# A change to a kernel

A Trainium2 kernel in raw Bass. Each change is traced through the code before it is run; then its result is given, and at the end why.

## The inputs

From the reference program:

~~~python
kernel_name = 'mk_seq_postln_d1_jaxref_r8_3d1109'
~~~

The reference program's inputs, by name, type and shape:

~~~text
L0_attn_x: float32 [4, 256, 256]
L0_attn_w_in: float32 [1280, 256]
L0_attn_w_out: float32 [256, 256]
L0_ffn_gate_w: float32 [64, 256]
L0_ffn_experts_w1: float32 [64, 176, 256]
L0_ffn_experts_w2: float32 [64, 256, 176]
L0_ffn_shared_gate_up: float32 [704, 256]
L0_ffn_shared_down: float32 [256, 352]
~~~

## The kernel

This version passes the check below.

~~~python
from contextlib import ExitStack
import concourse.bass as bass
from concourse import mybir
P = 128
F32 = mybir.dt.float32
BF16 = mybir.dt.bfloat16
U32 = mybir.dt.uint32
I32 = mybir.dt.int32
ALU = mybir.AluOpType
ACT = mybir.ActivationFunctionType
AX_X = mybir.AxisListType.X
B, S, D = 4, 256, 256
T = B * S
TT = T // P
TB = S // P
DC = D // P
HEADS, HD, CHUNK = 16, 16, 64
E, I, K = 64, 176, 6
IH = I // 2
SI = 2 * I
SM = [128, 128, 96]
UNITS = [(n, 0, T // 2) for n in range(3)] + [(n, 2 * S, 3 * S) for n in range(3)] + [(n, 3 * S, T) for n in range(3)]
RMS_EPS, LN_EPS = 1.1920928955078125e-07, 1e-5
W = DC * S
LANE = 2 * HEADS
PMIN, PMAX = 1e-6, 1e6
XC, XV, XI, XW = D, D + E, D + E + 8, D + E + 16
TOP = 2 * E * P
MISS = 8192.0
BIG = 3.0e38
U = 8
UP = U // 2
WP = 12
GROUPS = [1, 1] + [2] * 13 + [1] * 4
IA, IB = P, I - P
ODD = 64
HP = 2 * P + P
G = 4
LAG = 4
C_ID, C_TRI, C_ONE = 0, 128, 256
C_BASE = 384
C_OWN = C_BASE + E
C_IDS = C_OWN + E
C_HS = C_IDS + TT * 8
C_HX = C_HS + DC * LANE
C_TWO, C_EPS, C_RMS = C_HX + 2 * P, C_HX + 2 * P + 1, C_HX + 2 * P + 2
C_END = C_HX + 2 * P + 4
KQ, KK, KV, KA, KG = 0, 1, 2, 3, 4
BK, BV, BA, BG = 1, 2, 3, 4
QIN = (0, 6, 7, 4)
QOUT = (0, 6, 7, 0)
def build(nc, x_tok, x_t, w_in, w_out, gate, w1, w2, gu, down, const, out):
    rows_dram = nc.dram_tensor("slot_rows", [E * P, XW], F32).ap()
    part_dram = nc.dram_tensor("part_rows", [T * K, D], F32).ap()
    with ExitStack() as ctx:
        def sb(name, shape, dt=F32):
            return ctx.enter_context(nc.sbuf_tensor(name, shape, dt))
        def sem(name):
            return ctx.enter_context(nc.semaphore(name))
        bank = [ctx.enter_context(nc.psum_tensor(f"bank{i}", [P, 512], F32)) for i in range(8)]
        cst = sb("cst", [P, C_END])
        xtok = sb("xtok", [P, TT, D])
        xT = sb("xT", [P, B, DC, S])
        win = sb("win", [P, 5, DC, D])
        wout = sb("wout", [P, DC, D])
        gatew = sb("gatew", [P, DC, E])
        guw = sb("guw", [P, DC, 2 * SI])
        downw = sb("downw", [P, 3, D])
        tri = sb("tri", [P, P], BF16)
        ones = sb("ones", [P, P], BF16)
        shared_mem = sb("shared_mem", [P, 18 * W])
        (av0, av1, kk0, kk1, vv0, vv1, gg0, gg1, og0, og1, pref, wk, st, yT) = [
            shared_mem[:, i * W:(i + 1) * W] for i in range(14)]
        qn = [shared_mem[:, (14 + b) * W:(15 + b) * W] for b in range(B)]
        av, kk, vv, gg, og = (av0, av1), (kk0, kk1), (vv0, vv1), (gg0, gg1), (og0, og1)
        sq = (kk1, vv1, gg1, og1)
        xgT, hT, ysb = [shared_mem[:, i * U * D:(i + 1) * U * D].rearrange("p (u d) -> p u d", u=UP if i < 2 else U)
                        for i in range(3)]
        heads = sb("heads", [P, W])
        msq = sb("msq", [P, S])
        rsq = sb("rsq", [P, S])
        res = sb("res", [P, TB, D])
        bst = sb("bst", [P, TB, 6])
        mv = sb("mv", [P, TB, 2])
        rstd = sb("rstd", [P, TB])
        x1 = sb("x1", [P, TT, XW])
        base = sb("base", [P, TT, D])
        x1T = sb("x1T", [P, DC, T])
        top = sb("top", [P, TB, 8])
        ntop = sb("ntop", [P, TB])
        left = sb("left", [P, TB, E])
        lg = sb("lg", [P, TB, E])
        mask = sb("mask", [P, TT, E], BF16)
        ex = sb("ex", [P, TB, E])
        den = sb("den", [P, TB])
        fits = sb("fits", [P, TT, E])
        place_v = sb("place_v", [P, TB, E])
        slot = sb("slot", [P, TT * K], U32)
        sg = [sb(f"sg{i}", [P, 512]) for i in range(2)]
        hsh = sb("hsh", [P, 3, T])
        w1s = sb("w1s", [P, WP - 4, 2 * DC * I])
        w2s = sb("w2s", [P, WP - 4, 3 * D])
        N1, N2 = 2 * DC * I, 3 * D
        inner = hsh[:].rearrange("p n t -> p (n t)")
        spare = [xT[:].rearrange("p b c s -> p (b c s)"), win[:].rearrange("p k c n -> p (k c n)"),
                 inner[:, 0:N1 + N2], inner[:, N1 + N2:2 * (N1 + N2)]]
        w1r = [w1s[:, u, :] for u in range(WP - 4)] + [m[:, 0:N1] for m in spare]
        w2r = [w2s[:, u, :] for u in range(WP - 4)] + [m[:, N1:N1 + N2] for m in spare]
        TD = TT * D
        parts = [xtok[:].rearrange("p t d -> p (t d)"), xT[:].rearrange("p b c s -> p (b c s)"),
                 win[:].rearrange("p k c n -> p (k c n)")[:, 0:TD], hsh[:].rearrange("p n t -> p (n t)")[:, 0:TD],
                 shared_mem[:, 3 * U * D:3 * U * D + TD]]
        parts.append(parts[0])
        xg = sb("xg", [P, U, XW])
        same = sb("same", [P, G, 8])
        found = sb("found", [P, G])
        wts = sb("wts", [P, E])
        rid = sb("rid", [P, E], U32)
        fmv = sb("fmv", [P, TT, 2])
        fstd = sb("fstd", [P, TT])
        fshift = sb("fshift", [P, TT])
        cnt = sb("cnt", [P, E])
        meta = sb("meta", [1, 1], I32)
        over_w = sb("over_w", [P, TT, E])
        over_z = sb("over_z", [P, TT * K], U32)
        over_f = sb("over_f", [P, TT, K])
        ident = cst[:, C_ID:C_ID + P]
        x_loaded = [sem(f"x_loaded{b}") for b in range(B)]
        k_loaded = [sem(f"k_loaded{i}") for i in range(5)]
        loaded = [sem(f"loaded{i}") for i in range(7)]
        LX, LWOUT, LGATE, LGU, LDN, LCST, LDN2 = range(7)
        warm = sem("warm")
        zero_ready = sem("zero_ready")
        rows_zeroed = sem("rows_zeroed")
        tri_ready = sem("tri_ready")
        q_ready = sem("q_ready")
        q_squared = sem("q_squared")
        q_copied = sem("q_copied")
        sumsq_ready = sem("sumsq_ready")
        msq_ready = sem("msq_ready")
        rsq_ready = sem("rsq_ready")
        qscale_ready = sem("qscale_ready")
        qn_ready = sem("qn_ready")
        proj_ready = sem("proj_ready")
        evac = sem("evac")
        kv_ready = sem("kv_ready")
        gated_q_ready = sem("gated_q_ready")
        gated_v_ready = sem("gated_v_ready")
        y_ready = sem("y_ready")
        attn_ready = sem("attn_ready")
        attn_used = sem("attn_used")
        var_ready = sem("var_ready")
        rstd_ready = sem("rstd_ready")
        x1_ready = sem("x1_ready")
        x1t_ready = sem("x1t_ready")
        x1t_copied = sem("x1t_copied")
        logit_ready = sem("logit_ready")
        logit_copied = sem("logit_copied")
        ntop_ready = sem("ntop_ready")
        exp_ready = sem("exp_ready")
        mask_ready = sem("mask_ready")
        rank_ready = sem("rank_ready")
        rank_used = sem("rank_used")
        slot_ready = sem("slot_ready")
        scattered = sem("scattered")
        last_scattered = [sem(f"last_scattered{k}") for k in range(6)]
        sh_gu_ready = sem("sh_gu_ready")
        sh_silu_ready = sem("sh_silu_ready")
        sh_h_ready = sem("sh_h_ready")
        sh_y_ready = sem("sh_y_ready")
        sh_y_used = sem("sh_y_used")
        cnt_ready = sem("cnt_ready")
        meta_ready = sem("meta_ready")
        w_ready = [sem(f"w_ready{u}") for u in range(WP)]
        xg_ready = [sem(f"xg_ready{u}") for u in range(UP)]
        put = [sem(f"put{u}") for u in range(U)]
        found_ready = sem("found_ready")
        xt_ready = sem("xt_ready")
        xt_copied = sem("xt_copied")
        h_ready = sem("h_ready")
        silu_ready = sem("silu_ready")
        ymm_ready = sem("ymm_ready")
        y_copied = sem("y_copied")
        routed_done = sem("routed_done")
        over_zero = sem("over_zero")
        over_zidx = sem("over_zidx")
        over_loaded = sem("over_loaded")
        over_h = sem("over_h")
        over_silu = sem("over_silu")
        over_ymm = sem("over_ymm")
        over_added = sem("over_added")
        over_step = sem("over_step")
        sp_turn = sem("sp_turn")
        parts_loaded = [sem(f"parts_loaded{i}") for i in range(7)]
        parts_used = sem("parts_used")
        fvar_ready = sem("fvar_ready")
        fstd_ready = sem("fstd_ready")
        scale_ready = sem("scale_ready")
        fin_ready = sem("fin_ready")
        fin_last = sem("fin_last")
        out_stored = sem("out_stored")
        dstep = sem("dstep")
        block = ctx.enter_context(nc.Block())
        @block.sync
        def _(sp):
            for kind in (KQ, KA, KK, KV, KG):
                sp.dma_start(win[:, kind], w_in[kind].rearrange("p (c n) -> p c n", c=DC)).then_inc(k_loaded[kind], 16)
                if kind == KQ:
                    sp.dma_start(cst[:], const).then_inc(loaded[LCST], 16)
            sp.dma_start(wout[:], w_out.rearrange("(c p) n -> p c n", p=P)).then_inc(loaded[LWOUT], 16)
            sp.dma_start(xtok[:], x_tok.rearrange("(t p) d -> p t d", p=P)).then_inc(loaded[LX], 16)
            sp.dma_start(gatew[:], gate.rearrange("(c p) n -> p c n", p=P)).then_inc(loaded[LGATE], 16)
            sp.wait_ge(zero_ready, 1)
            sp.dma_start(rows_dram.rearrange("(p n u) w -> p n (u w)", p=P, u=U),
                         xg[:].rearrange("p u w -> p (u w)")[:, None, :].broadcast_to([P, E // U, U * XW])
                         ).then_inc(rows_zeroed, 16)
            sp.dma_start(guw[:], gu.rearrange("(c p) n -> p c n", p=P)).then_inc(loaded[LGU], 16)
            sp.dma_start(downw[:, 0:2, :], down[0:2 * P].rearrange("(c p) n -> p c n", p=P)).then_inc(loaded[LDN], 16)
            sp.dma_start(downw[0:SM[2], 2, :], down[2 * P:SI]).then_inc(loaded[LDN2], 16)
            def load_weights(j):
                sp.dma_start(w1r[j % WP], w1[j * P:(j + 1) * P, :]).then_inc(w_ready[j % WP], 16)
                sp.dma_start(w2r[j % WP], w2[j * P:(j + 1) * P, :]).then_inc(w_ready[j % WP], 16)
            def load_rows(j):
                u = 2 * j % U
                sp.dma_start(xg[:, u:u + 2, :], rows_dram[2 * j * P:2 * (j + 1) * P, :].rearrange("(n p) w -> p n w", p=P)
                             ).then_inc(xg_ready[j % UP], 16)
            for j in range(WP - 2):
                if j == WP - 4:
                    sp.wait_ge(proj_ready, 4 * B)
                load_weights(j)
            sp.wait_ge(scattered, 16 * (TT - TB) * K)
            for j in range(UP):
                if 2 * j < K:
                    for k in range(2 * j, 2 * j + 2):
                        sp.wait_ge(last_scattered[k], 16 * TB)
                load_rows(j)
            for j in range(UP, E // 2):
                sp.wait_ge(xt_ready, j - UP + 1)
                sp.wait_ge(found_ready, (2 * (j - UP) + 1) // G + 1)
                load_rows(j)
                if WP - 2 <= j + 2 < E // 2:
                    if j + 2 < WP:
                        sp.wait_ge(sh_y_used, TT)
                    else:
                        sp.wait_ge(ymm_ready, j + 2 - WP + 1)
                    load_weights(j + 2)
            sp.wait_ge(meta_ready, 1)
            over = sp.value_load(meta[0:1, 0:1], min_val=0, max_val=1)
            with sp.If(over > 0):
                sp.wait_ge(ymm_ready, E // 2)
                with sp.Fori(0, E // 2) as n:
                    sp.dma_start(w1r[0], w1[bass.ds(n * P, P), :]).then_inc(over_loaded, 16)
                    sp.dma_start(w2r[0], w2[bass.ds(n * P, P), :]).then_inc(over_loaded, 16)
                    sp.wait_ge(over_ymm, 2 * TT * n + 2 * TT)
                    sp.sem_inc(sp_turn, 1)
                sp.wait_ge(routed_done, 1)
            rows = part_dram.rearrange("(k p t) d -> k p (t d)", k=K, p=P)
            for k in range(K):
                if k == 0:
                    for e in range(E - K - U + 1, E - K + 1):
                        sp.wait_ge(put[e % U], 16 * (e // U + 1))
                else:
                    sp.wait_ge(put[(E - K + k) % U], 16 * ((E - K + k) // U + 1))
                if k == K - 1:
                    sp.wait_ge(parts_used, 1)
                for h in range(2 if k == K - 1 else 1):
                    n = TD // 2 if k == K - 1 else TD
                    sp.dma_start(parts[k][:, h * n:(h + 1) * n], rows[k][:, h * n:(h + 1) * n]
                                 ).then_inc(parts_loaded[k + h], 16)
            for t in range(TT):
                if t < TT - 1:
                    sp.wait_ge(fin_ready, t + 1)
                else:
                    sp.wait_ge(fin_last, 1)
                sp.dma_start(out[t * P:(t + 1) * P, :], base[:, t, :]).then_inc(out_stored, 16)
            sp.wait_ge(out_stored, 16 * TT)
        @block.gpsimd
        def _(pool):
            nc.gpsimd.memset(xg[:], 0.0).then_inc(zero_ready, 1)
            def gates(b):
                i = b % 2
                pool.wait_ge(evac, 5 * b + 3)
                nc.gpsimd.tensor_tensor(kk[i], kk[i], vv[i], ALU.mult).then_inc(kv_ready, 1)
                pool.wait_ge(evac, 5 * b + 5)
                nc.gpsimd.tensor_tensor(og[i], og[i], vv[i], ALU.mult).then_inc(gated_v_ready, 1)
                pool.wait_ge(qn_ready, b + 1)
                nc.gpsimd.tensor_tensor(gg[i], gg[i], qn[b], ALU.mult).then_inc(gated_q_ready, 1)
            def spread(t, k, done):
                n = t * K + k
                nc.gpsimd.indirect_dma_start(rows_dram, bass.IndirectOffsetOnAxis(ap=slot[:, n:n + 1], axis=0),
                                             x1[:, t, :], None, bounds_check=E * P - 1, oob_is_err=False
                                             ).then_inc(done, 16)
            gates(0)
            gates(1)
            pool.wait_ge(rows_zeroed, 16)
            for t in range(TT - TB):
                pool.wait_ge(slot_ready, t // TB + 1)
                for k in range(K):
                    spread(t, k, scattered)
            pool.wait_ge(slot_ready, B)
            for k in range(K):
                for t in range(TT - TB, TT):
                    spread(t, k, last_scattered[k])
            def put_rows(e):
                pool.wait_ge(found_ready, e // G + 1)
                pool.wait_ge(y_copied, e + 1)
                nc.gpsimd.indirect_dma_start(part_dram, bass.IndirectOffsetOnAxis(ap=rid[:, e:e + 1], axis=0),
                                             ysb[:, e % U, :], None, bounds_check=T * K - 1, oob_is_err=False
                                             ).then_inc(put[e % U], 16)
            for e in range(E):
                put_rows(e)
            for u in range(U):
                pool.wait_ge(put[u], 16 * (E // U))
            pool.wait_ge(meta_ready, 1)
            over = pool.value_load(meta[0:1, 0:1], min_val=0, max_val=1)
            with pool.If(over > 0):
                pool.wait_ge(over_zidx, 5)
                nc.gpsimd.memset(ysb[:, 0, :], 0.0).then_inc(over_zero, 1)
                pool.wait_ge(over_zero, 1)
                for n in range(TT * K):
                    nc.gpsimd.indirect_dma_start(part_dram, bass.IndirectOffsetOnAxis(ap=over_z[:, n:n + 1], axis=0),
                                                 ysb[:, 0, :], None, bounds_check=T * K - 1, oob_is_err=False
                                                 ).then_inc(over_step, 16)
                pool.wait_ge(over_step, 16 * TT * K)
                pool.wait_ge(over_added, E * (TT + 1))
            pool.sem_inc(routed_done, 1)
        @block.scalar
        def _(act):
            for b in range(B):
                act.dma_start(xT[:, b], x_t[b].rearrange("p (c t) -> p c t", c=DC)).then_inc(x_loaded[b], 16)
            act.wait_ge(warm, 1)
            nc.scalar.activation(fstd[:, 0:1], fstd[:, 1:2], ACT.Sqrt)
            for b in range(B):
                act.wait_ge(q_copied, b + 1)
                nc.scalar.activation(sq[b], qn[b], ACT.Square).then_inc(q_squared, 1)
            act.wait_ge(loaded[LCST], 16)
            act.wait_ge(sumsq_ready, B)
            nc.scalar.activation(msq[:], bank[5][:, 0:S], ACT.Sqrt, bias=cst[:, C_RMS:C_RMS + 1]).then_inc(msq_ready, 1)
            def keep_a(b):
                if b >= 2:
                    act.wait_ge(y_ready, b - 1)
                act.wait_ge(proj_ready, 4 * b + 1)
                nc.scalar.activation(av[b % 2][:], bank[BA][:], ACT.Sigmoid, bias=cst[:, C_TWO:C_TWO + 1]).then_inc(evac, 1)
            def keep_k(b):
                act.wait_ge(proj_ready, 4 * b + 2)
                nc.scalar.activation(kk[b % 2][:], bank[BK][:], ACT.Tanh).then_inc(evac, 1)
            def keep_v(b):
                act.wait_ge(proj_ready, 4 * b + 3)
                nc.scalar.activation(vv[b % 2][:], bank[BV][:], ACT.Copy).then_inc(evac, 1)
            def keep_g(b):
                act.wait_ge(proj_ready, 4 * b + 4)
                nc.scalar.activation(gg[b % 2][:], bank[BG][:], ACT.Sigmoid).then_inc(evac, 1)
                nc.scalar.activation(og[b % 2][:], bank[BG][:], ACT.Sigmoid, scale=-1.0).then_inc(evac, 1)
            def root(b):
                act.wait_ge(var_ready, b + 1)
                if b > 0:
                    act.wait_ge(x1_ready, b)
                nc.scalar.activation(rstd[:], mv[:, :, 1], ACT.Sqrt, bias=cst[:, C_EPS:C_EPS + 1]).then_inc(rstd_ready, 1)
            def keep_x1t(b):
                act.wait_ge(x1t_ready, b + 1)
                nc.scalar.activation(x1T[:, :, b * S:(b + 1) * S],
                                     bank[6][:].rearrange("p (c t) -> p c t", c=DC), ACT.Copy).then_inc(x1t_copied, 1)
            def power(b):
                act.wait_ge(ntop_ready, b + 1)
                if b > 0:
                    act.wait_ge(slot_ready, b)
                for i in range(TB):
                    nc.scalar.activation(ex[:, i, :], lg[:, i, :], ACT.Exp,
                                         bias=ntop[:, i:i + 1]).then_inc(exp_ready, 1)
            def shared_gate(n):
                m = SM[n % 3]
                act.wait_ge(sh_gu_ready, 2 * n + 1)
                if n >= 2:
                    act.wait_ge(sh_h_ready, n - 1)
                w = UNITS[n][2] - UNITS[n][1]
                nc.scalar.activation(sg[n % 2][0:m, 0:w], bank[1 + n % 2][0:m, 0:w], ACT.Silu).then_inc(sh_silu_ready, 1)
            keep_a(0)
            keep_k(0)
            keep_v(0)
            keep_g(0)
            keep_a(1)
            keep_k(1)
            root(0)
            keep_v(1)
            keep_g(1)
            keep_x1t(0)
            power(0)
            keep_a(2)
            keep_k(2)
            keep_v(2)
            keep_g(2)
            keep_a(3)
            root(1)
            keep_k(3)
            keep_v(3)
            keep_x1t(1)
            power(1)
            keep_g(3)
            shared_gate(0)
            root(2)
            shared_gate(1)
            keep_x1t(2)
            power(2)
            shared_gate(2)
            shared_gate(3)
            shared_gate(4)
            root(3)
            shared_gate(5)
            keep_x1t(3)
            power(3)
            for n in range(6, 9):
                shared_gate(n)
            def silu(j):
                act.wait_ge(h_ready, j + 1)
                if j >= UP:
                    act.wait_ge(ymm_ready, j - UP + 1)
                nc.scalar.activation(hT[:, j % UP, 0:HP], bank[2 + j % 2][:, 0:HP], ACT.Silu).then_inc(silu_ready, 1)
            def weigh_y(e):
                act.wait_ge(found_ready, e // G + 1)
                if e >= U:
                    act.wait_ge(put[e % U], 16 * (e // U))
                act.wait_ge(ymm_ready, e // 2 + 1)
                nc.scalar.activation(ysb[:, e % U, :], bank[4 + e % 4][:, 0:D], ACT.Copy,
                                     scale=wts[:, e:e + 1]).then_inc(y_copied, 1)
            firsts = [sum(GROUPS[:g]) for g in range(len(GROUPS) + 1)]
            for s in range(1, len(GROUPS) + 2):
                if s <= len(GROUPS):
                    for j in range(firsts[s - 1], firsts[s]):
                        silu(j)
                if s >= 2:
                    for e in range(2 * firsts[s - 2], 2 * firsts[s - 1]):
                        weigh_y(e)
            act.wait_ge(meta_ready, 1)
            over = act.value_load(meta[0:1, 0:1], min_val=0, max_val=1)
            with act.If(over > 0):
                with act.Fori(0, E // 2) as n:
                    for i in range(2):
                        for t in range(TT):
                            act.wait_ge(over_h, 2 * TT * n + i * TT + t + 1)
                            nc.scalar.activation(hT[:, 0, 0:HP], bank[2][:, 0:HP], ACT.Silu).then_inc(over_silu, 1)
            def root_f(g):
                act.wait_ge(fvar_ready, g + 1)
                nc.scalar.activation(fstd[:, g * TB:(g + 1) * TB], fmv[:, g * TB:(g + 1) * TB, 1], ACT.Sqrt,
                                     bias=cst[:, C_EPS:C_EPS + 1]).then_inc(fstd_ready, 1)
            def scale_f(t):
                act.wait_ge(scale_ready, t // TB + 1)
                nc.scalar.activation(base[:, t, :], base[:, t, :], ACT.Identity, bias=fshift[:, t:t + 1],
                                     scale=fstd[:, t:t + 1]).then_inc(fin_ready, 1)
            for g in range(TT // TB):
                root_f(g)
                if g > 0:
                    scale_f(TB * g - 2)
                    scale_f(TB * g - 1)
            scale_f(TT - 2)
        @block.tensor
        def _(pe):
            mm, tp = nc.tensor.matmul, nc.tensor.transpose
            def project(out, kind, b):
                for c2 in range(DC):
                    for c in range(DC):
                        last = mm(out[:, c2 * S:(c2 + 1) * S], win[:, kind, c, c2 * P:(c2 + 1) * P],
                                  xT[:, b, c, :], start=(c == 0), stop=(c == DC - 1))
                return last
            def sum_squares(b):
                pe.wait_ge(q_squared, b + 1)
                for c in range(DC):
                    last = mm(bank[5][b * LANE:(b + 1) * LANE, 0:S],
                              cst[:, C_HS + c * LANE:C_HS + (c + 1) * LANE],
                              sq[b][:, c * S:(c + 1) * S], start=(c == 0), stop=(c == DC - 1))
                last.then_inc(sumsq_ready, 1)
            def spread_scale(b):
                r = slice(b * LANE, (b + 1) * LANE)
                for c in range(DC):
                    last = mm(bank[QOUT[b]][:, c * S:(c + 1) * S], cst[r, C_HX + c * P:C_HX + (c + 1) * P],
                              rsq[r, :], start=True, stop=True)
                last.then_inc(qscale_ready, 1)
            def kind(b, bk, k, done):
                if b == 0:
                    pe.wait_ge(k_loaded[k], 16)
                else:
                    pe.wait_ge(evac, 5 * (b - 1) + done)
                project(bank[bk], k, b).then_inc(proj_ready, 1)
            A_KIND, K_KIND, V_KIND, G_KIND = (BA, KA, 1), (BK, KK, 2), (BV, KV, 3), (BG, KG, 5)
            def attend(b):
                pe.wait_ge(y_ready, b + 1)
                if b == 0:
                    pe.wait_ge(loaded[LWOUT], 16)
                    pe.wait_ge(qn_ready, 3)
                else:
                    pe.wait_ge(attn_used, b)
                for i in range(TB):
                    for c in range(DC):
                        last = mm(bank[7][:, i * D:(i + 1) * D], yT[:, c * S + i * P:c * S + (i + 1) * P],
                                  wout[:, c, :], start=(c == 0), stop=(c == DC - 1))
                last.then_inc(attn_ready, 1)
            def turn_x1(b):
                pe.wait_ge(x1_ready, b + 1)
                if b > 0:
                    pe.wait_ge(x1t_copied, b)
                for i in range(TB):
                    for c in range(DC):
                        last = tp(bank[6][:, c * S + i * P:c * S + (i + 1) * P],
                                  x1[:, b * TB + i, c * P:(c + 1) * P], ident)
                last.then_inc(x1t_ready, 1)
            def logits(b):
                pe.wait_ge(x1t_copied, b + 1)
                if b == 0:
                    pe.wait_ge(loaded[LGATE], 16)
                    pe.wait_ge(msq_ready, 1)
                else:
                    pe.wait_ge(logit_copied, b)
                for i in range(TB):
                    for c in range(DC):
                        last = mm(bank[5][:, i * E:(i + 1) * E], x1T[:, c, b * S + i * P:b * S + (i + 1) * P],
                                  gatew[:, c, :], start=(c == 0), stop=(c == DC - 1))
                last.then_inc(logit_ready, 1)
            def ranks(b):
                pe.wait_ge(mask_ready, b + 1)
                if b == 0:
                    pe.wait_ge(tri_ready, 2)
                else:
                    pe.wait_ge(rank_used, b)
                for i in range(TB):
                    tile = b * TB + i
                    o = bank[0][:, i * E:(i + 1) * E]
                    last = mm(o, tri[:], mask[:, tile, :], start=True, stop=(tile == 0))
                    for k in range(tile):
                        last = mm(o, ones[:], mask[:, k, :], start=False, stop=(k == tile - 1))
                last.then_inc(rank_ready, 1)
            def shared_up(u, part):
                n, t0, t1 = UNITS[u]
                m = SM[n]
                if part == 0:
                    if u == 0:
                        pe.wait_ge(loaded[LGU], 16)
                        pe.wait_ge(evac, 5 * (B - 1) + 2)
                    if u == 1:
                        pe.wait_ge(evac, 5 * B)
                    pe.wait_ge(x1t_copied, t1 // S)
                    if u >= 2:
                        pe.wait_ge(sh_h_ready, u - 1)
                col = part * SI + n * P
                for c in range(DC):
                    last = mm(bank[1 + 2 * part + u % 2][0:m, 0:t1 - t0], guw[:, c, col:col + m], x1T[:, c, t0:t1],
                              start=(c == 0), stop=(c == DC - 1))
                last.then_inc(sh_gu_ready, 1)
            def shared_both(u):
                shared_up(u, 0)
                shared_up(u, 1)
            def shared_down(t):
                if t == 0:
                    pe.wait_ge(loaded[LDN], 16)
                    pe.wait_ge(loaded[LDN2], 16)
                    pe.wait_ge(attn_used, B)
                    pe.wait_ge(x1t_copied, B)
                pe.wait_ge(sh_h_ready, 3 if t < 4 else 6 if t < 6 else 9)
                if t >= 2:
                    pe.wait_ge(sh_y_used, t - 1)
                for n, m in enumerate(SM):
                    last = mm(bank[6 + t % 2][:, 0:D], hsh[0:m, n, t * P:(t + 1) * P], downw[0:m, n, :],
                              start=(n == 0), stop=(n == 2))
                last.then_inc(sh_y_ready, 1)
            pe.wait_ge(k_loaded[KQ], 16)
            for b in range(B):
                pe.wait_ge(x_loaded[b], 16)
                project(bank[QIN[b]], KQ, b).then_inc(q_ready, 1)
            pe.wait_ge(loaded[LCST], 16)
            for b in range(B - 1):
                sum_squares(b)
            kind(0, *A_KIND)
            sum_squares(B - 1)
            kind(0, *K_KIND)
            kind(0, *V_KIND)
            pe.wait_ge(q_copied, B)
            kind(0, *G_KIND)
            pe.wait_ge(rsq_ready, 1)
            for b in range(B - 1):
                spread_scale(b)
            kind(1, *A_KIND)
            kind(1, *K_KIND)
            pe.wait_ge(qn_ready, 1)
            spread_scale(B - 1)
            attend(0)
            kind(1, *V_KIND)
            kind(1, *G_KIND)
            turn_x1(0)
            logits(0)
            kind(2, *A_KIND)
            ranks(0)
            kind(2, *K_KIND)
            kind(2, *V_KIND)
            kind(2, *G_KIND)
            kind(3, *A_KIND)
            attend(1)
            kind(3, *K_KIND)
            kind(3, *V_KIND)
            turn_x1(1)
            logits(1)
            kind(3, *G_KIND)
            ranks(1)
            shared_both(0)
            attend(2)
            shared_both(1)
            turn_x1(2)
            logits(2)
            shared_up(2, 0)
            ranks(2)
            shared_up(2, 1)
            shared_both(3)
            attend(3)
            shared_both(4)
            shared_both(5)
            turn_x1(3)
            logits(3)
            shared_down(0)
            shared_down(1)
            ranks(3)
            for u in range(6, 9):
                shared_both(u)
            for t in range(2, TT):
                shared_down(t)
            pe.wait_ge(rank_used, B)
            for k in range(TT):
                last = mm(bank[5][:, 0:E], ones[:], mask[:, k, :], start=(k == 0), stop=(k == TT - 1))
            last.then_inc(cnt_ready, 1)
            def turn_x(j):
                pe.wait_ge(xg_ready[j % UP], 16 * (j // UP + 1))
                if j >= 2:
                    pe.wait_ge(xt_copied, j - 1)
                for i in range(2):
                    for c in range(DC):
                        last = tp(bank[j % 2][:, i * D + c * P:i * D + (c + 1) * P],
                                  xg[:, (2 * j + i) % U, c * P:(c + 1) * P], ident)
                last.then_inc(xt_ready, 1)
            def up_first(j):
                pe.wait_ge(w_ready[j % WP], 32 * (j // WP + 1))
                if j >= 2:
                    pe.wait_ge(silu_ready, j - 1)
                if j == 0:
                    pe.wait_ge(meta_ready, 1)
                    pe.wait_ge(sh_h_ready, 9)
                pe.wait_ge(xt_copied, j + 1)
                for i in range(2):
                    for c in range(DC):
                        w = (i * DC + c) * I
                        mm(bank[2 + j % 2][:, i * P:(i + 1) * P], w1r[j % WP][:, w:w + IA],
                           xgT[:, j % UP, i * D + c * P:i * D + (c + 1) * P], start=(c == 0), stop=(c == DC - 1))
            def up_rest(j):
                for c in range(DC):
                    for i in range(2):
                        w = (i * DC + c) * I
                        last = mm(bank[2 + j % 2][i * ODD:i * ODD + IB, 2 * P:3 * P], w1r[j % WP][:, w + IA:w + I],
                                  xgT[:, j % UP, i * D + c * P:i * D + (c + 1) * P], start=(c == 0), stop=(c == DC - 1))
                last.then_inc(h_ready, 1)
            def down_first(j):
                pe.wait_ge(silu_ready, j + 1)
                for i in range(2):
                    mm(bank[4 + (2 * j + i) % 4][:, 0:D], hT[:, j % UP, i * P:(i + 1) * P], w2r[j % WP][:, i * D:(i + 1) * D],
                       start=True, stop=False)
            def down_rest(j):
                for i in range(2):
                    r = slice(i * ODD, i * ODD + IB)
                    last = mm(bank[4 + (2 * j + i) % 4][:, 0:D], hT[r, j % UP, 2 * P:3 * P], w2r[j % WP][r, 2 * D:3 * D],
                              start=False, stop=True)
                last.then_inc(ymm_ready, 1)
            firsts = [sum(GROUPS[:g]) for g in range(len(GROUPS) + 1)]
            pairs = [range(firsts[g], firsts[g + 1]) for g in range(len(GROUPS))]
            for s in range(len(GROUPS) + 2):
                if s < len(GROUPS) and s != 1:
                    for j in pairs[s]:
                        turn_x(j)
                if 1 <= s <= len(GROUPS):
                    for j in pairs[s - 1]:
                        up_first(j)
                if s >= 2:
                    if s == 3:
                        pe.wait_ge(sh_y_used, TT)
                    if s >= 4:
                        pe.wait_ge(y_copied, 2 * firsts[s - 1] - 4)
                    for j in pairs[s - 2]:
                        down_first(j)
                if 1 <= s <= len(GROUPS):
                    for j in pairs[s - 1]:
                        up_rest(j)
                if s >= 2:
                    for j in pairs[s - 2]:
                        down_rest(j)
                if s == 1:
                    turn_x(1)
            over = pe.value_load(meta[0:1, 0:1], min_val=0, max_val=1)
            with pe.If(over > 0):
                pe.wait_ge(y_copied, E)
                with pe.Fori(0, E // 2) as n:
                    pe.wait_ge(over_loaded, 32 * n + 32)
                    for i in range(2):
                        r = slice(i * ODD, i * ODD + IB)
                        for t in range(TT):
                            for c in range(DC):
                                mm(bank[2][:, i * P:(i + 1) * P], w1r[0][:, (i * DC + c) * I:(i * DC + c) * I + IA],
                                   x1T[:, c, t * P:(t + 1) * P], start=(c == 0), stop=(c == DC - 1))
                            for c in range(DC):
                                last = mm(bank[2][r, 2 * P:3 * P], w1r[0][:, (i * DC + c) * I + IA:(i * DC + c + 1) * I],
                                          x1T[:, c, t * P:(t + 1) * P], start=(c == 0), stop=(c == DC - 1))
                            last.then_inc(over_h, 1)
                            pe.wait_ge(over_silu, 2 * TT * n + i * TT + t + 1)
                            pe.wait_ge(over_added, 2 * (TT + 1) * n + i * (TT + 1) + t + 1)
                            mm(bank[6][:, 0:D], hT[:, 0, i * P:(i + 1) * P], w2r[0][:, i * D:(i + 1) * D],
                               start=True, stop=False)
                            last = mm(bank[6][:, 0:D], hT[r, 0, 2 * P:3 * P], w2r[0][r, 2 * D:3 * D],
                                      start=False, stop=True)
                            last.then_inc(over_ymm, 1)
        @block.vector
        def _(dve):
            v = nc.vector
            steps = [0]
            def link(ins):
                steps[0] += 1
                ins.then_inc(dstep, 1)
                dve.wait_ge(dstep, steps[0])
            v.memset(fstd[:, 1:2], 1.0).then_inc(warm, 1)
            link(v.memset(heads[:], 0.0))
            link(v.memset(heads[:].rearrange("p (n s) -> p n s", s=CHUNK)[:, :, 0], 1.0))
            link(v.memset(top[:, :, 6:8], BIG))
            for b in range(B):
                dve.wait_ge(q_ready, b + 1)
                v.tensor_copy(qn[b], bank[QIN[b]][:]).then_inc(q_copied, 1)
            dve.wait_ge(loaded[LCST], 16)
            v.tensor_copy(tri[:], cst[:, C_TRI:C_TRI + P]).then_inc(tri_ready, 1)
            v.tensor_copy(ones[:], cst[:, C_ONE:C_ONE + P]).then_inc(tri_ready, 1)
            link(v.tensor_copy(x1[:, :, XI:XI + 8], cst[:, C_IDS:C_IDS + TT * 8].rearrange("p (t k) -> p t k", k=8)))
            def scale_q(b):
                dve.wait_ge(qscale_ready, b + 1)
                v.tensor_tensor(qn[b], qn[b], bank[QOUT[b]][:], ALU.mult).then_inc(qn_ready, 1)
            def prefix(b):
                a = av[b % 2]
                dve.wait_ge(evac, 5 * b + 1)
                link(v.tensor_scalar(a[:], a[:], 0.6, 0.9995, ALU.max, ALU.min))
                link(v.tensor_tensor_scan(pref, heads[:], a[:], 0.0, ALU.max, ALU.mult))
                link(v.memset(a[:, S:S + 1], 0.0))
            def recur(b):
                i = b % 2
                if b < 2:
                    dve.wait_ge(kv_ready, b + 1)
                else:
                    dve.wait_ge(evac, 5 * b + 3)
                    link(v.tensor_tensor(kk[i], kk[i], vv[i], ALU.mult))
                link(v.scalar_tensor_tensor(wk, pref, PMIN, kk[i], ALU.min, ALU.mult))
                link(v.tensor_tensor_scan(st, av[i][:], wk, 0.0, ALU.mult, ALU.add))
            def gate_state(b):
                i = b % 2
                if b < 2:
                    dve.wait_ge(gated_q_ready, b + 1)
                    dve.wait_ge(gated_v_ready, b + 1)
                else:
                    dve.wait_ge(evac, 5 * b + 5)
                    link(v.tensor_tensor(gg[i], gg[i], qn[b], ALU.mult))
                    link(v.tensor_tensor(og[i], og[i], vv[i], ALU.mult))
                link(v.scalar_tensor_tensor(wk, st, PMAX, gg[i], ALU.mult, ALU.mult))
                if b > 0:
                    dve.wait_ge(attn_ready, b)
                v.tensor_tensor(yT, wk, og[i], ALU.add).then_inc(y_ready, 1)
            def moments(b):
                dve.wait_ge(attn_ready, b + 1)
                if b == 0:
                    dve.wait_ge(loaded[LX], 16)
                v.tensor_tensor(res[:], bank[7][:].rearrange("p (t d) -> p t d", t=TB),
                                xtok[:, b * TB:(b + 1) * TB, :], ALU.add).then_inc(attn_used, 1)
                dve.wait_ge(attn_used, b + 1)
                for i in range(TB):
                    link(v.bn_stats(bst[:, i, :], res[:, i, :]))
                for i in range(TB):
                    ins = v.bn_aggr(mv[:, i, :], bst[:, i, :])
                ins.then_inc(var_ready, 1)
            def norm(b):
                dve.wait_ge(rstd_ready, b + 1)
                link(v.reciprocal(rstd[:], rstd[:]))
                for i in range(TB):
                    ins = v.tensor_scalar(x1[:, b * TB + i, 0:D], res[:, i, :], mv[:, i, 0:1], rstd[:, i:i + 1],
                                          ALU.subtract, ALU.mult)
                ins.then_inc(x1_ready, 1)
                dve.wait_ge(x1_ready, b + 1)
            def choose(b):
                dve.wait_ge(logit_ready, b + 1)
                if b > 0:
                    dve.wait_ge(exp_ready, TB * b)
                v.tensor_copy(lg[:], bank[5][:, 0:TB * E].rearrange("p (t e) -> p t e", t=TB)).then_inc(logit_copied, 1)
                dve.wait_ge(logit_copied, b + 1)
                for i in range(TB):
                    link(v.max(left[:, i, 0:8], lg[:, i, :]))
                v.tensor_scalar(ntop[:], left[:, :, 0], -1.0, None, ALU.mult).then_inc(ntop_ready, 1)
                link(v.tensor_copy(top[:, :, 0:6], left[:, :, 0:6]))
                for i in range(TB):
                    link(v.match_replace(left[:, i, :], top[:, i, :], lg[:, i, :], -BIG))
                v.tensor_scalar(mask[:, b * TB:(b + 1) * TB, :], left[:], -0.5 * BIG, None, ALU.is_lt).then_inc(mask_ready, 1)
                dve.wait_ge(mask_ready, b + 1)
            def place(b):
                t0, t1 = b * TB, (b + 1) * TB
                m = mask[:, t0:t1, :]
                dve.wait_ge(exp_ready, TB * (b + 1))
                for i in range(TB):
                    link(v.scalar_tensor_tensor(ex[:, i, :], ex[:, i, :], 1.0, mask[:, t0 + i, :], ALU.mult, ALU.mult,
                                                accum_out=den[:, i:i + 1]))
                link(v.reciprocal(den[:], den[:]))
                for i in range(TB):
                    link(v.tensor_scalar(x1[:, t0 + i, XC:XC + E], ex[:, i, :], den[:, i:i + 1], None, ALU.mult))
                dve.wait_ge(rank_ready, b + 1)
                rank = bank[0][:, 0:TB * E].rearrange("p (t e) -> p t e", t=TB)
                link(v.scalar_tensor_tensor(fits[:, t0:t1, :], rank, P - 0.5, m, ALU.is_lt, ALU.mult))
                v.tensor_tensor(place_v[:], cst[:, None, C_BASE:C_BASE + E].broadcast_to([P, TB, E]), rank,
                                ALU.subtract).then_inc(rank_used, 1)
                dve.wait_ge(rank_used, b + 1)
                link(v.tensor_tensor(place_v[:], place_v[:], fits[:, t0:t1, :], ALU.mult))
                for i in range(TB):
                    link(v.max(x1[:, t0 + i, XV:XV + 8], place_v[:, i, :]))
                v.tensor_scalar(slot[:, t0 * K:t1 * K].rearrange("p (t k) -> p t k", k=K), x1[:, t0:t1, XV:XV + K],
                                -1.0, float(TOP), ALU.mult, ALU.add).then_inc(slot_ready, 1)
            def shared_h(u):
                n, t0, t1 = UNITS[u]
                m = SM[n]
                dve.wait_ge(sh_gu_ready, 2 * u + 2)
                dve.wait_ge(sh_silu_ready, u + 1)
                v.tensor_tensor(hsh[0:m, n, t0:t1], sg[u % 2][0:m, 0:t1 - t0],
                                bank[3 + u % 2][0:m, 0:t1 - t0], ALU.mult).then_inc(sh_h_ready, 1)
            def add_shared(t):
                dve.wait_ge(sh_y_ready, t + 1)
                v.tensor_tensor(base[:, t, :], x1[:, t, 0:D], bank[6 + t % 2][:, 0:D], ALU.add).then_inc(sh_y_used, 1)
            dve.wait_ge(msq_ready, 1)
            v.reciprocal(rsq[:], msq[:]).then_inc(rsq_ready, 1)
            prefix(0)
            recur(0)
            for b in range(B - 1):
                scale_q(b)
            gate_state(0)
            scale_q(B - 1)
            prefix(1)
            moments(0)
            norm(0)
            choose(0)
            place(0)
            recur(1)
            gate_state(1)
            prefix(2)
            moments(1)
            norm(1)
            recur(2)
            choose(1)
            place(1)
            gate_state(2)
            shared_h(0)
            prefix(3)
            moments(2)
            shared_h(1)
            norm(2)
            recur(3)
            choose(2)
            place(2)
            gate_state(3)
            shared_h(2)
            shared_h(3)
            moments(3)
            shared_h(4)
            norm(3)
            shared_h(5)
            choose(3)
            place(3)
            for u in range(6, 9):
                shared_h(u)
            for t in range(TT):
                add_shared(t)
            dve.wait_ge(cnt_ready, 1)
            link(v.tensor_scalar(cnt[:], bank[5][:, 0:E], P + 0.5, None, ALU.is_gt))
            link(v.tensor_reduce(found[:, 0:1], cnt[:], AX_X, ALU.max))
            v.tensor_copy(meta[:], found[0:1, 0:1]).then_inc(meta_ready, 1)
            dve.wait_ge(meta_ready, 1)
            def look(g):
                u = g * G % U
                for j in range(G // 2):
                    dve.wait_ge(xg_ready[u // 2 + j], 16 * (g * G // U + 1))
                own = cst[:, C_OWN + g * G:C_OWN + (g + 1) * G]
                link(v.tensor_tensor(same[:], xg[:, u:u + G, XV:XV + 8], own[:, :, None].broadcast_to([P, G, 8]),
                                     ALU.is_equal))
                link(v.tensor_tensor(same[:], same[:], xg[:, u:u + G, XI:XI + 8], ALU.mult))
                link(v.tensor_reduce(found[:], same[:], AX_X, ALU.add))
                for j in range(G):
                    e = g * G + j
                    v.tensor_copy(wts[:, e:e + 1], xg[:, u + j, XC + e:XC + e + 1])
                v.tensor_scalar(rid[:, g * G:(g + 1) * G], found[:], MISS, None, ALU.add).then_inc(found_ready, 1)
            def keep_x(j):
                if j >= UP:
                    dve.wait_ge(h_ready, j - UP + 1)
                dve.wait_ge(xt_ready, j + 1)
                v.tensor_copy(xgT[:, j % UP, :], bank[j % 2][:, 0:2 * D]).then_inc(xt_copied, 1)
            for j in range(E // 2):
                keep_x(j)
                if 2 * j % G == 0:
                    look(2 * j // G)
            over_n = dve.value_load(meta[0:1, 0:1], min_val=0, max_val=1)
            with dve.If(over_n > 0):
                v.tensor_scalar(over_w[:], fits[:], -1.0, 1.0, ALU.mult, ALU.add).then_inc(over_zidx, 1)
                v.tensor_scalar(over_f[:], x1[:, :, XV:XV + K], 0.5, -MISS, ALU.is_lt, ALU.mult).then_inc(over_zidx, 1)
                dve.wait_ge(over_zidx, 2)
                v.tensor_tensor(over_w[:], over_w[:], x1[:, :, XC:XC + E], ALU.mult).then_inc(over_zidx, 1)
                v.tensor_tensor(over_f[:], over_f[:], x1[:, :, XI:XI + K], ALU.add).then_inc(over_zidx, 1)
                dve.wait_ge(over_zidx, 4)
                v.tensor_scalar(over_z[:].rearrange("p (t k) -> p t k", k=K), over_f[:], 2 * MISS, None,
                                ALU.add).then_inc(over_zidx, 1)
                dve.wait_ge(over_zidx, 5)
                with dve.Fori(0, E // 2) as n:
                    for i in range(2):
                        e = bass.ds(n * 2 + i, 1)
                        v.tensor_copy(found[:, 0:1], over_w[:, 0, e]).then_inc(over_added, 1)
                        for t in range(TT):
                            dve.wait_ge(over_ymm, 2 * TT * n + i * TT + t + 1)
                            v.scalar_tensor_tensor(base[:, t, :], bank[6][:, 0:D], over_w[:, t, e], base[:, t, :],
                                                   ALU.mult, ALU.add).then_inc(over_added, 1)
            flat = base[:].rearrange("p t d -> p (t d)")
            for k in range(K - 1):
                dve.wait_ge(parts_loaded[k], 16)
                v.tensor_tensor(flat, flat, parts[k], ALU.add).then_inc(parts_used, 1)
                dve.wait_ge(parts_used, k + 1)
            def last_add(g):
                dve.wait_ge(parts_loaded[K - 1 + g // 2], 16)
                c = slice(g * TB * D, (g + 1) * TB * D)
                link(v.tensor_tensor(flat[:, c], flat[:, c], parts[K - 1][:, c], ALU.add))
                for i in range(TB):
                    link(v.bn_stats(bst[:, i, :], base[:, g * TB + i, :]))
                for i in range(TB):
                    ins = v.bn_aggr(fmv[:, g * TB + i, :], bst[:, i, :])
                ins.then_inc(fvar_ready, 1)
            def scale(g):
                r = fstd[:, g * TB:(g + 1) * TB]
                dve.wait_ge(fstd_ready, g + 1)
                link(v.reciprocal(r, r))
                v.scalar_tensor_tensor(fshift[:, g * TB:(g + 1) * TB], fmv[:, g * TB:(g + 1) * TB, 0], -1.0, r,
                                       ALU.mult, ALU.mult).then_inc(scale_ready, 1)
            for g in range(TT // TB):
                last_add(g)
                if g > 0:
                    scale(g - 1)
            scale(TT // TB - 1)
            dve.wait_ge(scale_ready, TT // TB)
            t = TT - 1
            v.tensor_scalar(base[:, t, :], base[:, t, :], fmv[:, t, 0:1], fstd[:, t:t + 1],
                            ALU.subtract, ALU.mult).then_inc(fin_last, 1)
def constants():
    import numpy as np
    c = np.zeros((P, C_END), np.float32)
    p = np.arange(P)
    c[:, C_ID:C_ID + P] = np.eye(P)
    c[:, C_TRI:C_TRI + P] = p[:, None] < p[None, :]
    c[:, C_ONE:C_ONE + P] = 1.0
    c[:, C_BASE:C_BASE + E] = TOP - P * np.arange(E)
    c[:, C_OWN:C_OWN + E] = TOP - P * np.arange(E) - p[:, None]
    ids = np.zeros((P, TT, 8))
    ids[:, :, 0:K] = np.arange(K) * T + p[:, None, None] * TT + np.arange(TT)[None, :, None] - MISS
    c[:, C_IDS:C_IDS + TT * 8] = ids.reshape(P, TT * 8)
    c[:, C_TWO] = 2.0
    c[:, C_EPS] = LN_EPS
    c[:, C_RMS] = RMS_EPS
    for n in range(DC):
        head = n * (P // HD) + p // HD
        for half in range(2):
            c[p, C_HS + n * LANE + half * HEADS + head] = 1.0 / HD
        for b in range(B):
            c[b * LANE + head, C_HX + n * P + p] = 1.0
    return c
def kernel(**inputs):
    import numpy as np
    import concourse.bacc as bacc
    from concourse.bass_utils import run_bass_kernel_spmd
    nc = bacc.Bacc("TRN2", target_bir_lowering=False, num_devices=1)
    x = np.ascontiguousarray(inputs["L0_attn_x"]).reshape(T, D)
    w1 = np.asarray(inputs["L0_ffn_experts_w1"])
    w2 = np.asarray(inputs["L0_ffn_experts_w2"])
    turned = w2.transpose(0, 2, 1)
    pairs = np.zeros((E // 2, P, 3, D), np.float32)
    for i in range(2):
        pairs[:, :, i] = turned[i::2, 0:IA]
        pairs[:, i * ODD:i * ODD + IB, 2] = turned[i::2, IA:I]
    pairs = pairs.reshape(E // 2 * P, 3 * D)
    arrays = {
        "x_tok": x,
        "x_t": x.reshape(B, S, DC, P).transpose(0, 3, 2, 1).reshape(B, P, DC * S),
        "w_in": np.asarray(inputs["L0_attn_w_in"]).reshape(5, D, DC, P).transpose(0, 3, 2, 1).reshape(5, P, DC * D),
        "w_out": np.asarray(inputs["L0_attn_w_out"]).T,
        "gate": np.asarray(inputs["L0_ffn_gate_w"]).T,
        "w1": w1.reshape(E // 2, 2, I, DC, P).transpose(0, 4, 1, 3, 2).reshape(E // 2 * P, 2 * DC * I),
        "w2": pairs,
        "gu": np.asarray(inputs["L0_ffn_shared_gate_up"]).T,
        "down": np.asarray(inputs["L0_ffn_shared_down"]).T,
        "const": constants(),
    }
    arrays = {k: np.ascontiguousarray(a) for k, a in arrays.items()}
    aps = [nc.dram_tensor(k, a.shape, F32, kind="ExternalInput").ap() for k, a in arrays.items()]
    out = nc.dram_tensor("out", [T, D], F32, kind="ExternalOutput").ap()
    build(nc, *aps, out)
    r = run_bass_kernel_spmd(nc, [arrays], core_ids=[0])
    return r.results[0]["out"].reshape(B, S, D)
~~~

## The check

Each version is built for the chip and then run in the instruction-level simulator with its race detector on. The run must end, and the outputs must be finite and agree with the reference within bounds. A version can fail by a data race, a semaphore race, a deadlock, NaN or inf, wrong values, a read of memory that it has not written, or a refusal by the build. The simulator fills memory that was never written with NaN and refuses most reads of bytes that still belong to an earlier tile.

## Change 1, to the kernel above

~~~diff
--- before.py
+++ after.py
@@ -36,7 +36,7 @@
 ODD = 64
 HP = 2 * P + P
 G = 4
-LAG = 4
+EARLY = 2
 C_ID, C_TRI, C_ONE = 0, 128, 256
 C_BASE = 384
 C_OWN = C_BASE + E
@@ -121,6 +121,9 @@
         fshift = sb("fshift", [P, TT])
         cnt = sb("cnt", [P, E])
         meta = sb("meta", [1, 1], I32)
+        far = sb("far", [P, 8])
+        far_c = sb("far_c", [8, 1])
+        far_n = sb("far_n", [8, 1], I32)
         over_w = sb("over_w", [P, TT, E])
         over_z = sb("over_z", [P, TT * K], U32)
         over_f = sb("over_f", [P, TT, K])
@@ -171,6 +174,8 @@
         sh_y_used = sem("sh_y_used")
         cnt_ready = sem("cnt_ready")
         meta_ready = sem("meta_ready")
+        far_ready = sem("far_ready")
+        far_known = sem("far_known")
         w_ready = [sem(f"w_ready{u}") for u in range(WP)]
         xg_ready = [sem(f"xg_ready{u}") for u in range(UP)]
         put = [sem(f"put{u}") for u in range(U)]
@@ -255,12 +260,14 @@
                     sp.sem_inc(sp_turn, 1)
                 sp.wait_ge(routed_done, 1)
             rows = part_dram.rearrange("(k p t) d -> k p (t d)", k=K, p=P)
+            sp.wait_ge(far_known, 1)
+            sp.wait_ge(ymm_ready, E // 2 - WP + 4)
             for k in range(K):
-                if k == 0:
-                    for e in range(E - K - U + 1, E - K + 1):
+                if k < EARLY:
+                    sp.wait_ge(y_copied, sp.value_load(far_n[k:k + 1, 0:1], min_val=U + 1, max_val=E + U))
+                else:
+                    for e in range(E - K + k - (U - 1 if k == EARLY else 0), E - K + k + 1):
                         sp.wait_ge(put[e % U], 16 * (e // U + 1))
-                else:
-                    sp.wait_ge(put[(E - K + k) % U], 16 * ((E - K + k) // U + 1))
                 if k == K - 1:
                     sp.wait_ge(parts_used, 1)
                 for h in range(2 if k == K - 1 else 1):
@@ -430,6 +437,9 @@
                 if s >= 2:
                     for e in range(2 * firsts[s - 2], 2 * firsts[s - 1]):
                         weigh_y(e)
+            for u in range(U):
+                act.wait_ge(put[u], 16 * (E // U))
+                act.sem_inc(y_copied, 1)
             act.wait_ge(meta_ready, 1)
             over = act.value_load(meta[0:1, 0:1], min_val=0, max_val=1)
             with act.If(over > 0):
@@ -619,6 +629,8 @@
                 shared_both(u)
             for t in range(2, TT):
                 shared_down(t)
+            pe.wait_ge(far_ready, 1)
+            tp(bank[5][0:8, P:2 * P], far[:], ident)
             pe.wait_ge(rank_used, B)
             for k in range(TT):
                 last = mm(bank[5][:, 0:E], ones[:], mask[:, k, :], start=(k == 0), stop=(k == TT - 1))
@@ -865,13 +877,18 @@
             place(3)
             for u in range(6, 9):
                 shared_h(u)
-            for t in range(TT):
+            add_shared(0)
+            v.tensor_reduce(far[:], x1[:, :, XV:XV + 8].rearrange("p t k -> p k t"), AX_X, ALU.min).then_inc(far_ready, 1)
+            for t in range(1, TT):
                 add_shared(t)
             dve.wait_ge(cnt_ready, 1)
+            link(v.tensor_reduce(far_c[:], bank[5][0:8, P:2 * P], AX_X, ALU.min))
             link(v.tensor_scalar(cnt[:], bank[5][:, 0:E], P + 0.5, None, ALU.is_gt))
             link(v.tensor_reduce(found[:, 0:1], cnt[:], AX_X, ALU.max))
             v.tensor_copy(meta[:], found[0:1, 0:1]).then_inc(meta_ready, 1)
             dve.wait_ge(meta_ready, 1)
+            link(v.tensor_scalar(far_c[:], far_c[:], -1.0 / P, TOP / P + 0.505 + U, ALU.mult, ALU.add))
+            v.tensor_scalar(far_n[:], far_c[:], float(E + U), None, ALU.min).then_inc(far_known, 1)
             def look(g):
                 u = g * G % U
                 for j in range(G // 2):
~~~

### Trace

1. The hunks, in order.
- `LAG` goes and `EARLY = 2` comes; `LAG` is not used elsewhere.
- New SBUF tensors `far` [128,8] fp32, `far_c` [8,1] fp32, `far_n` [8,1] int32; new semaphores `far_ready`, `far_known`.
- Sync: waits on `far_known` and on `ymm_ready >= 24`. For k = 0, 1 the load of `parts[k]` waits on `y_copied` with a value loaded from `far_n[k]`. For k = 2 it waits on the puts of e = 53..60, for k = 3..5 on one put.
- Scalar: after the last `weigh_y`, eight `put[u] >= 128` waits, each followed by `act.sem_inc(y_copied, 1)`.
- Tensor: a transpose of `far` into `bank[5][0:8, 128:256]`.
- Vector: a min reduce into `far`, a min reduce into `far_c`, an affine map and a conversion into `far_n`.

2. `far`. It reads `x1[:, :, XV:XV + 8]`, written by `link(v.max(x1[:, t0 + i, XV:XV + 8], ...))` in `place(0..3)`. Each write is linked, and `place(3)` comes earlier, so all eight tiles are written and complete. The view "p k t" puts t innermost, which gives [128,8].

3. Bank 5 at the transpose. The latest earlier users are `logits(3)`, which writes columns 0:128, and the copy in `choose(3)`, which reads them and is closed by `dve.wait_ge(logit_copied, b + 1)`. The `far_ready` increment follows that on Vector, and `pe.wait_ge(far_ready, 1)` precedes the transpose.
- The output is [8,128] fp32 at partition 0, which matches a [128,8] input and the 128-wide `ident`.
- The count matmuls then write columns 0:64 with `start=(k == 0)`. The Trainium skill, "PSUM — Partial Sum Buffer", states that the first matmul clears bits and not data, and that matmuls complete in program order. So columns 128:256 survive, and `cnt_ready` covers the transpose.
- Vector reads them after `dve.wait_ge(cnt_ready, 1)`. The next Tensor write to bank 5 is `down_first(0)`, which comes after `pe.wait_ge(meta_ready, 1)` in `up_first(0)`, and that increment follows the linked `far_c` reduce.

4. Is there a cycle through `far_ready`? Vector issues it after `add_shared(0)`, which needs `sh_y_ready >= 1`, given by `shared_down(0)`. Tensor waits for it only after `shared_down(7)`. That step needs `sh_y_used >= 6` from `add_shared(0..5)`, and those need only earlier `shared_down` steps. No cycle forms.

5. The value of `far_n`. A placed entry is `TOP - 128 e - r` with r in 0..127, and the min over tokens picks the highest expert used at choice k.
- The affine gives -128 + e + r/128 + 128.505 + 8 = e + 8.505 + r/128, in [e + 8.505, e + 9.497].
- Rounding to nearest gives e + 9. A truncating conversion gives e + 8 for r <= 63. The Trainium skill does not say which applies.
- An unplaced entry (0) gives 136.5, which the clamp cuts to 72.
- The range is 9..72 under rounding, as declared. With 1024 tokens the highest first expert is far above 0, so truncation also stays inside.

6. What `y_copied >= e + 9` means. The count e + 9 <= 64 is raised by `weigh_y(e + 8)`, which ran after `act.wait_ge(put[e % U], 16 * (e // U))` for its own index. For e = 30, `weigh_y(38)` waits `put[6] >= 64`, the fourth put of slot 6 (6, 14, 22, 30). Earlier `weigh_y` calls cover every lower expert. Counts 65..72 stand for e = 56..63 through `put[u] >= 128`. For k = 0 the sort is descending in value, so the entry is the token's lowest expert, at most 58, and `far_n` is at most 67. For k = 1 it is at most 68. Under truncation, e + 8 would cover only up to put e - 1, a further possible fault.

7. Can two kinds of increment meet one wait on `y_copied`? Increments 1..64 are attached to the activation in `weigh_y` and fire on completion. Increments 65..72 are `act.sem_inc`, a sequencer instruction. The same PSUM page warns that a sequencer increment waits only for dispatch of earlier instructions, not for their completion.
- The first `sem_inc` follows only `act.wait_ge(put[0], 128)`, which is the put of expert 56. That put needed `pool.wait_ge(y_copied, 57)`, so it orders the `sem_inc` after activation 56 and no later one.
- `weigh_y(62)` and `weigh_y(63)` are dispatched just before it, and put 56 can have finished long before. The last groups are single pairs, so 56 is three pairs back.
- So `sem_inc` can raise the count to 63 or 64 while activation 62 or 63 is still writing `ysb`. Nor do puts 57..61 order the `sem_inc` of u = 1..5 after activations 62 and 63.
- `put_rows(63)` waits `pool.wait_ge(y_copied, e + 1)`, that is 64. Either `weigh_y(63)` or a `sem_inc` can meet it. No line on Scalar waits `y_copied >= 64` before the new loop.

8. Following it through. With `sem_inc` counted as the 64th, the scatter of `ysb[:, 7, :]` starts without any order to the activation that writes it. The stale rows of expert 55 could go out. The data race on `ysb` is a consequence; its cause is the ambiguous wait. The lack of order stands on every schedule, since nothing ties the first `sem_inc` to activations 57..63.

9. The early part loads. `parts[0]` is `xtok`, last read in `moments(3)`, which precedes `far_known` on Vector. `parts[1]` is `xT`, which is `spare[0]` = ring slot 8, used by j = 8 and 20. `parts[2]` (`win`) is slot 9, j = 21. `parts[3]` (`hsh`, columns 0:2048) spans slots 10 and 11, j = 22 and 23. `sp.wait_ge(ymm_ready, 24)` covers `down_rest(23)`, so all four are free. `parts[4]` does not overlap `ysb`, which ends at 3·2048.

10. The reads of `part_dram`. For k = 2 the highest expert is 60, and the waits on e = 53..60 cover all eight slots. For k = 3..5 the waits add 61, 62, 63. For k = 0, 1 the order rests on step 6, which holds only if counts map to unique increments, and step 7 shows they do not near 64. The `value_load` of `far_n[1:2]` reads partition 1; the Trainium skill does not say whether that is allowed.

11. Weighing. The bank 5 path, the buffer reuse and the wait graph close at quoted lines. The structural fault is the mixing of sequencer increments with completion increments on `y_copied`, with pool's waits at 63 and 64 open to either. It is met before the `ysb` race it permits, and it ranks above the truncation doubt of step 5. A build refusal of the register wait or the partition-1 load remains possible but is not shown by the printed lines. The forecast is a semaphore race on `y_copied`.

Verdict before the run: it fails with a semaphore race (chance of passing: 22 in 100).

### Result

The version failed with a semaphore race.

~~~text
SemaphoreRace: Activation (I-1463) increments semaphore 195:y_copied from 64 to 65 and is not ordered after Pool (I-817)'s wait for it >= 61, which can be met by Activation (I-1449) (incremented it to 61) and also by this update: on hardware the wait may pass after either.
~~~

## Trying a fix

Step 7 found it. I-1463 is the first `act.sem_inc(y_copied, 1)`, 64 to 65; the wait for 61 is `put_rows(60)`. `put[0]` at 128 orders only expert 56, so neither that wait nor I-1449 precedes it. Scalar must first see all 64 completions.

~~~diff
--- before.py
+++ after.py
@@ -438,4 +438,5 @@
                     for e in range(2 * firsts[s - 2], 2 * firsts[s - 1]):
                         weigh_y(e)
+            act.wait_ge(y_copied, E)
             for u in range(U):
                 act.wait_ge(put[u], 16 * (E // U))
~~~

Counts 1 to 64 then belong to activations alone, and every `sem_inc` is ordered after those completions, so no wait up to 64 can be met by one. The added wait needs only `weigh_y` increments already issued, so it closes no cycle. What remains is the conversion into `far_n`: truncation would let sync read `part_dram` one expert early. The partition-1 load is a smaller doubt. A pass is likely. Chance of passing: 84 in 100.

The patched version passed the check.

The run confirms that the added wait cures the race in the simulator; it was not run on a chip. It keeps the purpose of the change: a count of 65 or more was meant to follow all 64 completions. "`put[0]` at 128 orders only expert 56" is false: `put_rows(56)` waits for 57, so activations 0..56 are ordered. "Scalar must first see" is too strong: a separate semaphore for landed puts would also do. The pass does not settle the conversion into `far_n`.

## Why change 1 failed

For a wait for at least a count, an uncounted increment is safe when it is ordered after the wait or after the increments that the wait counted. The check applies this rule; for the wait for 61 the first `sem_inc` met neither condition. In the original kernel Pool's waits were safe because only the activations, in order, raised `y_copied`. On a chip a scatter could read `ysb` before its activation has written it (not run).

The trace in hindsight. The forecast was right, and step 7 decided it. Step 8 is false in "nothing ties the first `sem_inc` to activations 57..63". `weigh_y(62)` waits `ymm_ready >= 32`, raised by `down_rest(31)` after Tensor's wait for `2 * firsts[s - 1] - 4`, which is 60 at s = 20. That ties it to 57..59, and only 60..63 are loose. Step 7 makes the same slip in "The first `sem_inc` follows only" the `put[0]` wait: in Scalar's order it also follows the wait of `weigh_y(62)`. Pool's open waits are thus 61..64, where steps 7 and 11 named 63 and 64. The bounds 67 and 68 in step 6, and the highest expert 60 in step 10, are sure only when no row overflows its expert; step 5's own unplaced entry gives 72. The build accepted the register wait and the `value_load` of `far_n[1:2]`, which settles the refusal doubts of steps 10 and 11. The truncation doubt of steps 5 and 6, a guess about the conversion, remains in the patched version through `TOP / P + 0.505 + U`; the simulator pass does not settle it for the chip.

To carry over. When a change adds a `sem_inc` to a semaphore that engine instructions raise on completion, find the lowest count that the new increment can supply and check every wait at or above it, old or new. A count raised by `sem_inc` after a wait that shows "this DMA has landed" and a count that means "this activation has finished" can share a semaphore whose waits are all `wait_ge` if each increment is ordered, for each wait that does not count it, after that wait or after the increments that the wait counts.
